# Reordering of the pipeline's early steps 4 and 5 (value projection, attention, transposes of the quantised activations), with two PSUM evacuations moved to the Vector engine, and rebalanced work in the kernel's tail

A Trainium2 kernel in Tile, reviewed for correctness before it was run.

## The reference

~~~python
import numpy as np
import jax
import jax.numpy as jnp
def _softmax(x, axis=-1):
    return jax.nn.softmax(x, axis=axis)
def _gelu(x):
    return jax.nn.gelu(x, approximate=True)
def _silu(x):
    return jax.nn.silu(x)
def _sigmoid(x):
    return jax.nn.sigmoid(x)
def _layernorm(x, axis=-1, eps=1e-05):
    m = jnp.mean(x, axis=axis, keepdims=True)
    v = jnp.var(x, axis=axis, keepdims=True)
    return (x - m) / jnp.sqrt(v + eps)
def _scatter_add(tgt, idx, src, axis=0):
    return tgt.at[idx].add(src)
def _segment_sum(src, seg, n):
    return jax.ops.segment_sum(src, seg, n)
kernel_name = 'mk_seq_preln_d1_jaxref_r4_64e654'
def setup_inputs(seed: int=0):
    np.random.seed(seed)
    _w = jnp.asarray
    def _L0_attn_setup():
        import jax, jax.numpy as jnp
        import numpy as np
        GAMMA = 0.9
        SCALE_BASE = 512.0
        def _xpos(x, downscale=False):
            B, L, D = x.shape
            half = D // 2
            scale_vec = (jnp.arange(0, D, 2, dtype=jnp.float32) + 0.4 * D) / (1.4 * D)
            power = jnp.arange(L, dtype=jnp.float32) / SCALE_BASE
            scale = scale_vec[None, :] ** power[:, None]
            if downscale:
                scale = 1.0 / scale
            inv_freq = 1.0 / 10000.0 ** (jnp.arange(half, dtype=jnp.float32) / half)
            sinusoid = jnp.arange(L, dtype=jnp.float32)[:, None] * inv_freq[None, :]
            sin = jnp.repeat(jnp.sin(sinusoid) * scale, 2, axis=-1)
            cos = jnp.repeat(jnp.cos(sinusoid) * scale, 2, axis=-1)
            x_even = x[..., 0::2]
            x_odd = x[..., 1::2]
            rot = jnp.stack((-x_odd, x_even), axis=-1).reshape(x.shape)
            return x * cos + rot * sin
        def _get_D(seq_len):
            n = jnp.arange(seq_len, dtype=jnp.float32)[:, None]
            m = jnp.arange(seq_len, dtype=jnp.float32)[None, :]
            D = GAMMA ** jnp.abs(n - m)
            return D
        key = jax.random.key(seed)
        k1, k2, k3, k4 = jax.random.split(key, 4)
        B, L, H, Dh = (8, 512, 256, 256)
        X = jax.random.normal(k1, (B, L, H), dtype=jnp.float32)
        W_Q = jax.random.normal(k2, (H, Dh), dtype=jnp.float32) / H
        W_K = jax.random.normal(k3, (H, Dh), dtype=jnp.float32) / H
        W_V = jax.random.normal(k4, (H, Dh), dtype=jnp.float32) / H
        return {'X': X, 'W_Q': W_Q, 'W_K': W_K, 'W_V': W_V}
    _L0_attn_in = _L0_attn_setup()
    def _L0_ffn_setup():
        import jax, jax.numpy as jnp
        import numpy as np
        BLOCK = 16
        _GRID = jnp.array([0.0, 0.5, 1.0, 1.5, 2.0, 3.0, 4.0, 6.0], dtype=jnp.float32)
        _MID = jnp.array([0.25, 0.75, 1.25, 1.75, 2.5, 3.5, 5.0], dtype=jnp.float32)
        def fp4_quant_dequant(x):
            shape = x.shape
            xb = x.reshape(shape[:-1] + (shape[-1] // BLOCK, BLOCK))
            scale = jnp.max(jnp.abs(xb), axis=-1, keepdims=True) / 6.0
            scale = jnp.maximum(scale, jnp.float32(1e-12))
            xn = xb / scale
            idx = jnp.searchsorted(_MID, jnp.abs(xn))
            q = _GRID[idx] * jnp.sign(xn) * scale
            return q.reshape(shape)
        def fp4_linear(x, w):
            xq = fp4_quant_dequant(x)
            wq = fp4_quant_dequant(w)
            return jnp.einsum('bsk,nk->bsn', xq, wq)
        key = jax.random.key(seed)
        k1, k2, k3, k4 = jax.random.split(key, 4)
        H, I = (256, 704)
        x = jax.random.normal(k1, (4, 1024, H), dtype=jnp.float32)
        w_gate = jax.random.normal(k2, (I, H), dtype=jnp.float32) * 0.02
        w_up = jax.random.normal(k3, (I, H), dtype=jnp.float32) * 0.02
        w_down = jax.random.normal(k4, (H, I), dtype=jnp.float32) * 0.02
        return {'x': x, 'w_gate': w_gate, 'w_up': w_up, 'w_down': w_down}
    _L0_ffn_in = _L0_ffn_setup()
    _d = {'L0_attn_X': _L0_attn_in['X'], 'L0_attn_W_Q': _L0_attn_in['W_Q'], 'L0_attn_W_K': _L0_attn_in['W_K'], 'L0_attn_W_V': _L0_attn_in['W_V'], 'L0_ffn_w_gate': _L0_ffn_in['w_gate'], 'L0_ffn_w_up': _L0_ffn_in['w_up'], 'L0_ffn_w_down': _L0_ffn_in['w_down']}
    _x0 = _d['L0_attn_X']
    _d['L0_attn_X'] = jax.random.normal(jax.random.fold_in(jax.random.key(seed), 1), (8, 2048, 256), dtype=_x0.dtype)
    del _x0
    return _d
def reference(L0_attn_X, L0_attn_W_Q, L0_attn_W_K, L0_attn_W_V, L0_ffn_w_gate, L0_ffn_w_up, L0_ffn_w_down):
    def _L0_attn_ref(X, W_Q, W_K, W_V):
        import jax, jax.numpy as jnp
        import numpy as np
        GAMMA = 0.9
        SCALE_BASE = 512.0
        def _xpos(x, downscale=False):
            B, L, D = x.shape
            half = D // 2
            scale_vec = (jnp.arange(0, D, 2, dtype=jnp.float32) + 0.4 * D) / (1.4 * D)
            power = jnp.arange(L, dtype=jnp.float32) / SCALE_BASE
            scale = scale_vec[None, :] ** power[:, None]
            if downscale:
                scale = 1.0 / scale
            inv_freq = 1.0 / 10000.0 ** (jnp.arange(half, dtype=jnp.float32) / half)
            sinusoid = jnp.arange(L, dtype=jnp.float32)[:, None] * inv_freq[None, :]
            sin = jnp.repeat(jnp.sin(sinusoid) * scale, 2, axis=-1)
            cos = jnp.repeat(jnp.cos(sinusoid) * scale, 2, axis=-1)
            x_even = x[..., 0::2]
            x_odd = x[..., 1::2]
            rot = jnp.stack((-x_odd, x_even), axis=-1).reshape(x.shape)
            return x * cos + rot * sin
        def _get_D(seq_len):
            n = jnp.arange(seq_len, dtype=jnp.float32)[:, None]
            m = jnp.arange(seq_len, dtype=jnp.float32)[None, :]
            D = GAMMA ** jnp.abs(n - m)
            return D
        B, L, H = X.shape
        D = _get_D(L)
        Q = _xpos(X @ W_Q)
        K = _xpos(X @ W_K, downscale=True)
        V = X @ W_V
        scores = jnp.einsum('bqd,bkd->bqk', Q, K)
        p_attn = jax.nn.softmax(scores, axis=-1)
        p_attn = p_attn * D[None, :, :]
        return jnp.einsum('bqk,bkv->bqv', p_attn, V)
    def _L0_ffn_ref(x, w_gate, w_up, w_down):
        import jax, jax.numpy as jnp
        import numpy as np
        BLOCK = 16
        _GRID = jnp.array([0.0, 0.5, 1.0, 1.5, 2.0, 3.0, 4.0, 6.0], dtype=jnp.float32)
        _MID = jnp.array([0.25, 0.75, 1.25, 1.75, 2.5, 3.5, 5.0], dtype=jnp.float32)
        def fp4_quant_dequant(x):
            shape = x.shape
            xb = x.reshape(shape[:-1] + (shape[-1] // BLOCK, BLOCK))
            scale = jnp.max(jnp.abs(xb), axis=-1, keepdims=True) / 6.0
            scale = jnp.maximum(scale, jnp.float32(1e-12))
            xn = xb / scale
            idx = jnp.searchsorted(_MID, jnp.abs(xn))
            q = _GRID[idx] * jnp.sign(xn) * scale
            return q.reshape(shape)
        def fp4_linear(x, w):
            xq = fp4_quant_dequant(x)
            wq = fp4_quant_dequant(w)
            return jnp.einsum('bsk,nk->bsn', xq, wq)
        gate = fp4_linear(x, w_gate)
        y = fp4_linear(x, w_up)
        h = jax.nn.silu(gate) * y
        return fp4_linear(h, w_down)
    x = L0_attn_X
    x = x + _L0_attn_ref(_layernorm(x, axis=-1), L0_attn_W_Q, L0_attn_W_K, L0_attn_W_V)
    x = x + _L0_ffn_ref(_layernorm(x, axis=-1), L0_ffn_w_gate, L0_ffn_w_up, L0_ffn_w_down)
    return x
_drawn_inputs = setup_inputs
def setup_inputs(seed=0):
    import zlib
    import numpy as np
    out = dict(_drawn_inputs(seed))
    spreads = {}
    factors = {'L0_attn_W_Q': 25.63, 'L0_attn_W_K': 25.721, 'L0_attn_W_V': 24.952}
    for name, (base, spread) in spreads.items():
        noise = np.random.default_rng([zlib.crc32(name.encode()), seed]).standard_normal(out[name].shape)
        drawn = base * np.exp(spread * noise) if base else spread * noise
        out[name] = jnp.asarray(drawn.astype(out[name].dtype))
    for name, factor in factors.items():
        out[name] = (out[name] * factor).astype(out[name].dtype)
    return out
~~~

## The kernel before

This version passed the check below.

~~~python
from contextlib import ExitStack
import concourse.bass as bass
import concourse.tile as tile
from concourse import mybir
from concourse._compat import with_exitstack
from concourse.bass import ts
from concourse.masks import make_identity
F32 = mybir.dt.float32
I32 = mybir.dt.int32
AF = mybir.ActivationFunctionType
ALU = mybir.AluOpType
AX = mybir.AxisListType
P = 128
GROUP = 512
BPG = GROUP // P
BAND = 7
SQ = 32
NSQ = P // SQ
QBLK = 16
HALF = 8
EPS = 1e-5
SIXTH = 1.0 / 6.0
SHRINK = -0.75 * 2.0**-24
LEAST = 6e-12
EXPONENT = 0x7F800000
STEPS = 1.5 * 2.0**22
@with_exitstack
def preln_xpos_retention_fp4_ffn_kernel(
    ctx: ExitStack,
    tc: tile.TileContext,
    x: bass.AP,
    w_q: bass.AP,
    w_k: bass.AP,
    w_v: bass.AP,
    w_gate: bass.AP,
    w_up: bass.AP,
    w_down: bass.AP,
    rope: bass.AP,
    decay: bass.AP,
    out: bass.AP,
):
    nc = tc.nc
    B, L, H = x.shape
    F = w_gate.shape[0]
    HC = H // P
    NB = L // P
    NG = L // GROUP
    FH = F // 2
    FC = -(-F // P)
    cpool = ctx.enter_context(tc.tile_pool(name="consts", bufs=1))
    act_p = ctx.enter_context(tc.tile_pool(name="acts", bufs=4))
    prob_p = ctx.enter_context(tc.tile_pool(name="probs", bufs=2))
    ffn_p = ctx.enter_context(tc.tile_pool(name="ffn", bufs=2))
    small = ctx.enter_context(tc.tile_pool(name="small", bufs=4))
    dram = ctx.enter_context(tc.tile_pool(name="dram", bufs=4, space=bass.MemoryType.DRAM))
    ps_s = ctx.enter_context(tc.tile_pool(name="ps_s", bufs=3, space=bass.MemoryType.PSUM))
    ps_m = ctx.enter_context(tc.tile_pool(name="ps_m", bufs=2, space=bass.MemoryType.PSUM))
    ctx.enter_context(tc.manual_schedule())
    groups, tables, residual = {}, {}, {}
    def load_group(k):
        if k < B * NG:
            b, g = divmod(k, NG)
            xt = act_p.tile([P, BPG, H], F32, tag="x", bufs=2, name=f"x_{k}")
            src = x[b, g * GROUP : (g + 1) * GROUP, :].rearrange("(c p) d -> p c d", p=P)
            at_once = BPG if k else 1
            for c in range(0, BPG, at_once):
                nc.sync.dma_start(xt[:, c : c + at_once, :], src[:, c : c + at_once, :])
            groups[k] = xt
    EARLY = ([("q", 1), ("q", 2)], [("v", 3), ("q", 3)])
    def parts(n):
        name = ("v0", "v1", "k", "q")[n % BPG]
        k = NG + n // BPG - (name[0] == "v")
        regular = [(name, k)] if NG <= k < B * NG else []
        if n == BPG - 2:
            regular.append(("q", k))
        elif n == BPG - 1:
            regular = []
        return (EARLY[n] if n < len(EARLY) else []) + regular
    ROWS = {"q": 0, "k": 2}
    rotations = [("k", 0), ("q", 0)] + [("k", g) for g in range(1, NG)]
    rotations += [p for n in range(B * NB) for p in parts(n) if p[0] in ROWS]
    to_load = iter(rotations)
    def load_tables():
        for name, k in to_load:
            at = slice(k % NG * GROUP, (k % NG + 1) * GROUP)
            t = act_p.tile([P, 2, GROUP], F32, tag="rope", bufs=2, name=f"rope_{name}{k}")
            row = ROWS[name]
            nc.sync.dma_start(t, rope[row : row + 2, :, at].rearrange("t p l -> p t l"))
            tables[k, name] = t
            return
    def load_residual(n):
        b, i = divmod(n, NB)
        t = act_p.tile([P, H], F32, tag="xr", bufs=2, name=f"xr_{n}")
        nc.sync.dma_start(t, x[b, ts(i, P), :])
        residual[n] = t
    load_group(0)
    ident = cpool.tile([P, P], F32, name="ident")
    make_identity(nc, ident)
    def keep_busy(times, t):
        for j in range(times):
            nc.tensor.transpose(t[:, j % HALF, :], ident, ident)
    keep_busy(3 * HALF, ps_s.tile([P, HALF, P], F32, tag="s", name="idle"))
    plus_steps = cpool.tile([P, 1], F32, name="plus_steps")
    minus_steps = cpool.tile([P, 1], F32, name="minus_steps")
    nc.gpsimd.memset(plus_steps, STEPS / 4)
    nc.gpsimd.memset(minus_steps, -STEPS / 4)
    neg_half = cpool.tile([P, BPG], F32, name="neg_half")
    nc.gpsimd.memset(neg_half, -0.5)
    w_pair = {}
    raw_pair = {}
    def load_pair(name, src):
        raw = prob_p.tile([P, 2 * GROUP], F32, tag="p", bufs=2, name=f"w{name}_raw")[:, : HC * H]
        raw = raw.rearrange("p (c d) -> p c d", c=HC)
        nc.sync.dma_start(raw, src.rearrange("(c p) d -> p c d", p=P))
        raw_pair[name] = raw
    def separate(name):
        t = cpool.tile([P, HC, 2, H // 2], F32, name=f"w{name}_pair")
        for half in range(2):
            nc.scalar.copy(t[:, :, half, :], raw_pair[name][:, :, half::2])
        w_pair[name] = t
    load_pair("k", w_k)
    load_pair("q", w_q)
    load_group(1)
    wv_sb = cpool.tile([P, HC, H], F32, name="wv_sb")
    decay_sb = cpool.tile([P, 2 * BAND + 1, P], F32, name="decay_sb")
    wg_t = cpool.tile([P, HC, F], F32, name="wg_t")
    wu_t = cpool.tile([P, HC, F], F32, name="wu_t")
    wd_t = cpool.tile([P, FC, H], F32, name="wd_t")
    nc.gpsimd.memset(wd_t[: FC * P - F, FC - 1, :], 0.0)
    def layernorm_scale(mv, n, name):
        r = small.tile([P, BPG], F32, tag="rstd", name=f"rstd_{name}")
        nc.vector.tensor_scalar(r[:, :n], mv[:, :n, 1], EPS, None, ALU.add)
        nc.gpsimd.tensor_tensor(r[:, :n], r[:, :n], neg_half[:, :n], ALU.pow)
        return r
    def block_scales(amax, y, res, scale, inv):
        nc.vector.tensor_scalar(y, amax, LEAST, -4.0 * SIXTH, ALU.max, ALU.mult)
        nc.vector.scalar_tensor_tensor(res, amax, LEAST, y, ALU.max, ALU.add)
        nc.vector.scalar_tensor_tensor(res, y, 0.5, res, ALU.mult, ALU.add)
        nc.vector.scalar_tensor_tensor(scale, res, -4.0 * SIXTH, y, ALU.mult, ALU.add)
        nc.vector.reciprocal(inv, scale)
        return scale, inv
    class Fp4:
        def __init__(self, t, rows, n, name, big=None, scratch=None, wide_on=None):
            nb = n // QBLK
            self.rows, self.n, self.nb, self.name = rows, n, nb, name
            self.v = t[:rows, :n]
            self.v3 = self.v.rearrange("p (k e) -> p k e", e=QBLK)
            self.big, self.scratch, self.wide_on = big, scratch, wide_on or nc.gpsimd
        def small(self, tag, bufs=2):
            if self.scratch is not None:
                t, self.scratch = self.scratch[:, : self.nb], self.scratch[:, self.nb :]
                return t
            t = small.tile([P, F // QBLK], F32, tag=tag, bufs=bufs, name=f"{tag}_{self.name}")
            return t[: self.rows, : self.nb]
        def largest(self):
            self.amax = self.small("amax")
            nc.vector.tensor_reduce(self.amax, self.v3, AX.X, ALU.max, apply_absolute_value=True)
        def normalize(self, on=None):
            self.over_scale(*self.scales(), on)
        def scales(self):
            parts = self.small("sixth"), self.small("res"), self.small("scale", bufs=3)
            return block_scales(self.amax, *parts, self.small("inv"))
        def over_scale(self, scale, inv, on=None):
            self.scale = scale
            (on or self.wide_on).tensor_tensor(self.v3, self.v3, self.wide(inv), ALU.mult)
        def wide(self, t):
            return t.unsqueeze(2).broadcast_to([self.rows, self.nb, QBLK])
        def round(self, pieces=None, last_on=None):
            self.prepare()
            self.settle(pieces, last_on)
        def prepare(self, steps_on_scalar=False):
            v = self.v
            big = self.big
            if big is None:
                big = ffn_p.tile([P, F], F32, tag="big", name=f"big_{self.name}")
            big = big[: self.rows, : self.n]
            nc.vector.scalar_tensor_tensor(v, v, SHRINK, v, ALU.mult, ALU.add)
            nc.vector.tensor_scalar(
                big.bitcast(I32), v.bitcast(I32), EXPONENT, None, ALU.bitwise_and
            )
            if steps_on_scalar:
                nc.scalar.activation(big, big, AF.Relu, bias=minus_steps[: self.rows], scale=STEPS)
                nc.scalar.activation(big, big, AF.Identity, bias=plus_steps[: self.rows])
            else:
                nc.vector.tensor_scalar(big, big, STEPS, STEPS / 4, ALU.mult, ALU.max)
            self.steps = big
        def settle(self, pieces=None, last_on=None, on=None):
            on = on or self.wide_on
            wide = self.wide(self.scale)
            for k in pieces or [slice(0, self.nb)]:
                at = slice(k.start * QBLK, k.stop * QBLK)
                v, big = self.v[:, at], self.steps[:, at]
                on.tensor_tensor(v, v, big, ALU.add)
                on.tensor_tensor(v, v, big, ALU.subtract)
                (last_on or on).tensor_tensor(
                    self.v3[:, k], self.v3[:, k], wide[:, k], ALU.mult
                )
    def turn(dst, pieces, name, tag):
        n = sum(src.shape[-1] for src in pieces) // NSQ
        sq = prob_p.tile([P, dst.shape[-1]], F32, tag=tag, bufs=1, name=f"sq_{name}")
        sq = sq[:, : NSQ * n].rearrange("p (c f) -> p c f", c=NSQ)
        at = 0
        for src in pieces:
            w = src.shape[-1] // NSQ
            nc.vector.transpose(
                sq[:, :, at : at + w].rearrange("p c (k i) -> p k c i", i=SQ),
                src.rearrange("p (k c i) -> p k c i", c=NSQ, i=SQ),
            )
            at += w
        there = dram.tile([NSQ, SQ, NSQ, n], F32, tag=f"turn_{n}", name=f"there_{name}")
        nc.scalar.dma_start(there.rearrange("a i c f -> (a i) c f"), sq)
        dst = dst[:, : NSQ * n].rearrange("p (a f) -> p a f", a=NSQ)
        for c in range(NSQ):
            nc.sync.dma_start(dst[ts(c, SQ)], there[:, :, c, :].rearrange("a i f -> i a f"))
    def in_runs(t):
        return t.rearrange("p (a c i) -> p c a i", a=NSQ, i=SQ)
    LAST = (FC - 1) * P - (F - P)
    FULL = F // P
    REST = F - FULL * P
    weight_rows, weight_fp4, scratch = {}, {}, {}
    def hold_ffn_weights():
        for name in "gu":
            weight_rows[name] = act_p.tile(
                [P, FULL - 1, H], F32, tag="kt", bufs=2 * NG, name=f"w{name}_rows"
            )
        whole = act_p.tile([P, 2 * GROUP], F32, tag="kt", bufs=2 * NG, name="wgu_rows")
        weight_rows["r"] = whole[:, : 3 * H].rearrange("p (c k) -> p c k", c=3)
        scratch["r"] = whole[:, 3 * H :]
        big = act_p.tile([P, 2 * GROUP], F32, tag="kt", bufs=2 * NG, name="wbig")
        for c in range(HC):
            whole = act_p.tile([P, BPG * H], F32, tag="vt", bufs=6, name=f"wd_rows{c}")
            weight_rows["d", c] = whole[:, :F]
            scratch["gu"[c]] = whole[:, F:]
        for key in "gur":
            raw = weight_rows[key].rearrange("p c k -> p (c k)")
            weight_fp4[key] = Fp4(raw, P, raw.shape[-1], f"w{key}", big, scratch[key])
        for c in range(HC):
            weight_fp4["d", c] = Fp4(weight_rows["d", c], P, F, f"wd{c}", big)
    def load_ffn_weights(key):
        if key in ("g", "u"):
            src = {"g": w_gate, "u": w_up}[key]
            nc.sync.dma_start(
                weight_rows[key], src[: (FULL - 1) * P, :].rearrange("(c p) k -> p c k", p=P)
            )
        elif key == "r":
            raw = weight_rows[key]
            for c, src in enumerate((w_gate, w_up)):
                nc.sync.dma_start(raw[:, c, :], src[(FULL - 1) * P : FULL * P, :])
                nc.sync.dma_start(raw[c * REST : (c + 1) * REST, 2, :], src[FULL * P :, :])
        else:
            nc.sync.dma_start(weight_rows[key], w_down[ts(key[1], P), :])
    def turn_ffn_weights(key):
        raw = weight_rows.pop(key)
        if key[0] == "d":
            cols, per = ts(key[1], P), FC // 2
            for first in range(0, FC, per):
                pt = ps_m.tile([P, per, P], F32, tag="m", name=f"pt_wd_{first}")
                for fc in range(first, first + per):
                    at = min(fc * P, F - P)
                    nc.tensor.transpose(pt[:, fc - first, :], raw[:, at : at + P], ident)
                whole = min(per, FC - 1 - first)
                nc.scalar.copy(wd_t[:, first : first + whole, cols], pt[:, :whole, :])
                if whole < per:
                    nc.scalar.copy(wd_t[LAST:, FC - 1, cols], pt[LAST:, per - 1, :])
            return
        n = raw.shape[1]
        if key == "r":
            pts = []
            for hc in range(HC):
                pt = ps_m.tile([P, n, P], F32, tag="m", name=f"pt_wr_{hc}")
                for c in range(n):
                    nc.tensor.transpose(pt[:, c, :], raw[:, c, ts(hc, P)], ident)
                pts.append(pt)
            for c, dst in enumerate((wg_t, wu_t)):
                for hc, pt in enumerate(pts):
                    nc.scalar.copy(dst[:, hc, (FULL - 1) * P : FULL * P], pt[:, c, :])
                    nc.scalar.copy(dst[:, hc, FULL * P :], pt[:, 2, c * REST : (c + 1) * REST])
            return
        pt = ps_s.tile([P, 2 * GROUP], F32, tag="s", name=f"pt_w{key[0]}")
        pt = pt[:, : HC * n * P].rearrange("p (h c r) -> p h c r", h=HC, c=n)
        for hc in range(HC):
            for c in range(n):
                nc.tensor.transpose(pt[:, hc, c, :], raw[:, c, ts(hc, P)], ident)
        dst = {"g": wg_t, "u": wu_t}[key]
        nc.scalar.copy(dst[:, :, : n * P].rearrange("p h (c r) -> p h c r", c=n), pt)
    def scale_weights(key):
        weight_fp4[key].largest()
        weight_fp4[key].normalize()
    def round_weights(key):
        weight_fp4[key].round()
    def prepare_weights(key):
        weight_fp4[key].prepare()
    def settle_weights(key):
        weight_fp4[key].settle(on=nc.vector)
    down_max = small.tile([P, HC * (F // QBLK)], F32, tag="amax_wd", bufs=1, name="amax_wd")
    def largest_down(_):
        for c in range(HC):
            nc.vector.tensor_reduce(
                down_max[:, ts(c, F // QBLK)],
                weight_fp4["d", c].v3,
                AX.X,
                ALU.max,
                apply_absolute_value=True,
            )
    def scale_down(_):
        n = HC * (F // QBLK)
        y, res = (scratch["g"][:, k * n : (k + 1) * n] for k in range(2))
        scale, inv = (scratch["u"][:, k * n : (k + 1) * n] for k in range(2))
        block_scales(down_max, y, res, scale, inv)
        for c in range(HC):
            of = ts(c, F // QBLK)
            weight_fp4["d", c].over_scale(scale[:, of], inv[:, of])
    IN_STEPS = {
        (0, "exponentials"): [(largest_down, "d")],
        (0, "attend"): [(round_weights, "u"), (turn_ffn_weights, "g")],
        (1, "attend"): [(turn_ffn_weights, "u")],
        (1, "residual"): [(scale_down, "d")],
        (2, "maximum"): [(round_weights, "r")],
        (2, "gate"): [(turn_ffn_weights, "r")],
        (3, "exponentials"): [(prepare_weights, ("d", 0))],
        (3, "residual"): [(settle_weights, ("d", 0))],
        (4, "scores"): [(turn_ffn_weights, ("d", 0))],
        (4, "decays"): [(prepare_weights, ("d", 1))],
        (4, "residual"): [(settle_weights, ("d", 1))],
        (5, "scores"): [(turn_ffn_weights, ("d", 1))],
    }
    def weights_in_step(n, place):
        for stage, key in IN_STEPS.pop((n, place), ()):
            stage(key)
    qt, kt, vt = {}, {}, {}
    normed = {}
    def moments(k, blocks=range(BPG)):
        xt, n = groups[k], len(blocks)
        mv = small.tile([P, BPG, 2], F32, tag="mv4", bufs=2, name=f"mv_{k}_{blocks[0]}")
        for j, c in enumerate(blocks):
            st = small.tile([P, 6], F32, tag="st", name=f"st_{k}_{c}")
            nc.vector.bn_stats(st, xt[:, c, :])
            nc.vector.bn_aggr(mv[:, j, :], st)
        normed[k, blocks] = mv
    def deviations(k, blocks=range(BPG)):
        mv = normed[k, blocks]
        normed[k, blocks] = (mv, layernorm_scale(mv, len(blocks), f"a{k}_{blocks[0]}"))
    def statistics(k, blocks=range(BPG)):
        moments(k, blocks)
        deviations(k, blocks)
    def normalize(k, blocks=range(BPG)):
        xt, (mv, rstd) = groups[k], normed.pop((k, blocks))
        for j, c in enumerate(blocks):
            nc.vector.tensor_scalar(
                xt[:, c, :], xt[:, c, :], mv[:, j, 0:1], rstd[:, j : j + 1], ALU.subtract, ALU.mult
            )
    def normalize_on_scalar(k, blocks=range(BPG)):
        xt, (mv, rstd) = groups[k], normed.pop((k, blocks))
        minus = small.tile([P, BPG], F32, tag="minus", bufs=2, name=f"minus_{k}")
        nc.scalar.mul(minus, mv[:, :, 0], -1.0)
        for c in blocks:
            nc.scalar.activation(xt[:, c, :], xt[:, c, :], AF.Identity, bias=minus[:, c : c + 1])
        for c in blocks:
            nc.scalar.mul(xt[:, c, :], xt[:, c, :], rstd[:, c : c + 1])
    def turn_x(k):
        if k < NG or k == NG + 1:
            xt, normed[k] = groups.pop(k), []
            n, pool, tag = (BPG, ps_s, "s") if 0 < k < NG else (BPG // 2, ps_m, "m")
            for first in range(0, BPG, n):
                xn_t = act_p.tile([P, n, HC, P], F32, tag="xn_t", bufs=3, name=f"xnt_{k}_{first}")
                pt = pool.tile([P, n, HC, P], F32, tag=tag, name=f"pt_x_{k}_{first}")
                for c in range(n):
                    for hc in range(HC):
                        nc.tensor.transpose(pt[:, c, hc, :], xt[:, first + c, ts(hc, P)], ident)
                if first and not k:
                    nc.vector.tensor_copy(xn_t, pt)
                else:
                    for c in range(0, n, 2):
                        nc.scalar.copy(xn_t[:, c : c + 2], pt[:, c : c + 2])
                normed[k].append(xn_t)
            load_group(k + 2)
        else:
            xt = groups[k].rearrange("p c d -> p (c d)")
            turn(xt, [xt], f"x{k}", "sq")
    def keep_x(k):
        xt = groups.pop(k).rearrange("p c d -> p (c d)")
        xn_t = act_p.tile([P, BPG, HC, P], F32, tag="xn_t", bufs=3, name=f"xnt_{k}")
        nc.scalar.copy(
            xn_t.rearrange("p b h (a i) -> p (b h) a i", a=NSQ), in_runs(xt)
        )
        normed[k] = [xn_t]
        load_group(k + 2)
    projected = {}
    def project_rotated(k, name):
        pp = ps_s.tile([P, 2, GROUP], F32, tag="s", name=f"pp_{name}_{k}")
        n = GROUP // len(normed[k])
        for j, xn_t in enumerate(normed[k]):
            for half in range(2):
                for hc in range(HC):
                    nc.tensor.matmul(
                        pp[:, half, ts(j, n)],
                        w_pair[name][:, hc, half, :],
                        xn_t[:, :, hc, :],
                        start=(hc == 0),
                        stop=(hc == HC - 1),
                    )
        projected[k, name] = pp
    ROTATED = {"k": (kt, 2 * NG), "q": (qt, NG + 1)}
    def rotate(k, name):
        dst, bufs = ROTATED[name]
        pp, table = projected.pop((k, name)), tables.pop((k, name))
        t = act_p.tile([P, 2, GROUP], F32, tag=f"{name}t", bufs=bufs, name=f"{name}t_{k}")
        rots = []
        for half in range(2):
            rot = act_p.tile([P, GROUP], F32, tag="rot", bufs=3, name=f"rot_{name}{half}_{k}")
            nc.vector.tensor_tensor(t[:, half, :], pp[:, half, :], table[:, 0, :], ALU.mult)
            nc.vector.tensor_tensor(rot, pp[:, 1 - half, :], table[:, 1, :], ALU.mult)
            rots.append(rot)
        dst[divmod(k, NG)] = t
        def sums():
            for half, op in enumerate((ALU.subtract, ALU.add)):
                nc.gpsimd.tensor_tensor(t[:, half, :], t[:, half, :], rots[half], op)
        return sums
    HALVES = {"v": range(BPG), "v0": range(BPG // 2), "v1": range(BPG // 2, BPG)}
    def project_v(k, name="v"):
        xn_t, blocks = normed[k], HALVES[name]
        n = BPG // len(xn_t)
        pv = ps_s.tile([P, len(blocks), H], F32, tag="s", name=f"p{name}_{k}")
        for j, c in enumerate(blocks):
            for hc in range(HC):
                nc.tensor.matmul(
                    pv[:, j, :],
                    xn_t[c // n][:, c % n, hc, :],
                    wv_sb[:, hc, :],
                    start=(hc == 0),
                    stop=(hc == HC - 1),
                )
        projected[k, name] = pv
    def keep_v(k, name="v"):
        blocks, at = HALVES[name], divmod(k, NG)
        if blocks[0] == 0:
            vt[at] = act_p.tile([P, BPG, H], F32, tag="vt", bufs=6, name=f"v_{k}")
        nc.scalar.copy(vt[at][:, blocks[0] : blocks[-1] + 1, :], projected.pop((k, name)))
    total = B * NB
    raw_scores, prob = {}, {}
    def scores(n, half):
        b, i = divmod(n, NB)
        q = qt[b, i // BPG]
        ps = ps_s.tile([P, 2, GROUP], F32, tag="s", name=f"s_{n}_{half}")
        for dc in range(2):
            for j in range(2):
                nc.tensor.matmul(
                    ps[:, j, :],
                    q[:, dc, ts(i % BPG, P)],
                    kt[b, half * 2 + j][:, dc, :],
                    start=(dc == 0),
                    stop=(dc == 1),
                )
        raw_scores[n, half] = ps
    def maximum(n, half):
        if half == 0:
            raw_scores[n] = small.tile([P, 2], F32, tag="m2", name=f"m2_{n}")
        nc.vector.tensor_reduce(
            raw_scores[n][:, half : half + 1], raw_scores[n, half], AX.XY, ALU.max
        )
        if half == 1:
            nmax = small.tile([P, 1], F32, tag="nmax", name=f"nmax_{n}")
            nc.vector.tensor_reduce(nmax, raw_scores[n], AX.X, ALU.max, negate=True)
            raw_scores[n] = nmax
    def keys_of(n, half):
        i = n % NB
        return range(max(half * HALF, i - BAND), min(half * HALF + HALF - 1, i + BAND) + 1)
    exps, turned = {}, {}
    def exponentials(n):
        nmax = raw_scores.pop(n)
        sums = small.tile([P, 2], F32, tag="sums", name=f"sums_{n}")
        exps[n] = []
        for half in range(2):
            pr = prob_p.tile([P, 2 * GROUP], F32, tag="p", bufs=2, name=f"p_{n}_{half}")
            nc.scalar.activation(
                pr,
                raw_scores.pop((n, half)).rearrange("p j k -> p (j k)"),
                AF.Exp,
                bias=nmax,
                accum_out=sums[:, half : half + 1],
            )
            keys = keys_of(n, half)
            if keys:
                at = (keys[0] - half * HALF) * P
                exps[n].append(pr[:, at : at + len(keys) * P])
        rs = small.tile([P, 1], F32, tag="rs", name=f"rs_{n}")
        nc.scalar.activation(rs, sums[:, 0:1], AF.Identity, bias=sums[:, 1:2])
        prob[n] = rs
    def turn_p(n):
        pieces = exps.pop(n)
        if n == total - 1:
            pt = ps_s.tile([P, HALF, P], F32, tag="s", name=f"pt_p_{n}")
            (pr,) = pieces
            for j in range(pr.shape[-1] // P):
                nc.tensor.transpose(pt[:, j, :], pr[:, ts(j, P)], ident)
            turned[n] = pt.rearrange("p k (a i) -> p k a i", a=NSQ)
        else:
            runs = prob_p.tile([P, (2 * BAND + 1) * P], F32, tag="runs", bufs=1, name=f"runs_{n}")
            turn(runs, pieces, f"p{n}", "sq")
            turned[n] = in_runs(runs[:, : len(band(n)) * P])
    mid = {}
    def band(n):
        return [k for half in range(2) for k in keys_of(n, half)]
    ends_of = {}
    def whole(n):
        return BAND <= n % NB < NB - BAND
    def join_values(n):
        b, i = divmod(n, NB)
        v = small.tile([P, H], F32, tag="v_ends", bufs=1, name=f"v_ends_{n}")
        for k, half in ((i - BAND, slice(P // 2, P)), (i + BAND, slice(0, P // 2))):
            nc.scalar.copy(v[half], vt[b, k // BPG][half, k % BPG, :])
        ends_of[n] = v
    def decay_blocks(p_t, pt, at, of, w, d, rows=slice(0, P)):
        nc.vector.tensor_tensor(
            p_t[rows, at : at + w, :].rearrange("p k (a i) -> p k a i", a=NSQ),
            pt[rows, of : of + w],
            decay_sb[rows, d + BAND : d + BAND + w, :].rearrange("p k (a i) -> p k a i", a=NSQ),
            ALU.mult,
        )
    def decays(n):
        keys, pt = band(n), turned[n]
        p_t = prob_p.tile([P, 2 * BAND + 1, P], F32, tag="p_t", bufs=1, name=f"p_t_{n}")
        d0, first, last = keys[0] - n % NB, 0, len(keys)
        if whole(n):
            first, last = 1, last - 1
        for c in range(first, last, BPG):
            decay_blocks(p_t, pt, c, c, min(BPG, last - c), d0 + c)
        if whole(n):
            decay_blocks(p_t, pt, 0, 0, 1, -BAND, slice(P // 2, P))
            decay_blocks(p_t, pt, 0, 2 * BAND, 1, BAND, slice(0, P // 2))
        turned[n] = p_t
    attended = {}
    def attend(n):
        b, i = divmod(n, NB)
        po = ps_m.tile([P, H], F32, tag="m", name=f"o_{n}")
        keys, p_t = band(n), turned.pop(n)
        values = [(j, vt[b, k // BPG][:, k % BPG, :]) for j, k in enumerate(keys)]
        if whole(n):
            values = values[1:-1] + [(0, ends_of.pop(n))]
        for j, v in values:
            nc.tensor.matmul(
                po, p_t[:, j, :], v, start=(j == values[0][0]), stop=(j == values[-1][0])
            )
        attended[n] = po
    def inverse_sum(n):
        nc.vector.reciprocal(prob[n], prob[n])
    normal = {}
    def add_residual(n):
        if n < total - 1:
            x1 = ffn_p.tile([P, H], F32, tag="x1", bufs=5, name=f"x1_{n}")
        else:
            x1 = prob_p.tile([P, H], F32, tag="sq_x", bufs=1, name=f"x1_{n}")
        nc.vector.scalar_tensor_tensor(
            x1, attended.pop(n), prob.pop(n), residual.pop(n), ALU.mult, ALU.add
        )
        st = small.tile([P, 6], F32, tag="st", name=f"st2_{n}")
        mv = small.tile([P, 1, 2], F32, tag="mv1", bufs=2, name=f"mv2_{n}")
        nc.vector.bn_stats(st, x1)
        nc.vector.bn_aggr(mv[:, 0, :], st)
        normal[n] = (x1, mv, layernorm_scale(mv, 1, f"f{n}"))
    def normal_scales(n):
        x1, mv, rstd = normal.pop(n)
        xq = ffn_p.tile([P, H], F32, tag="xq", name=f"xq_{n}")
        if n != total - 2:
            nc.vector.tensor_scalar(xq, x1, mv[:, 0, 0:1], rstd[:, 0:1], ALU.subtract, ALU.mult)
        else:
            minus = small.tile([P, BPG], F32, tag="minus", bufs=2, name=f"minus_x{n}")
            nc.scalar.mul(minus[:, :1], mv[:, 0, 0:1], -1.0)
            nc.scalar.activation(xq, x1, AF.Identity, bias=minus[:, 0:1])
            nc.scalar.mul(xq, xq, rstd[:, 0:1])
        q = Fp4(xq, P, H, f"x{n}", wide_on=nc.vector if n == total - 1 else None)
        q.largest()
        q.normalize()
        mid[n] = (x1, xq, q)
    hid = {}
    def turn_xq(n):
        xq = mid[n][1]
        if n < 4 or n >= total - 2:
            pt = ps_m.tile([P, HC, P], F32, tag="m", name=f"pt_xq_{n}")
            for hc in range(HC):
                nc.tensor.transpose(pt[:, hc, :], xq[:, ts(hc, P)], ident)
            keep_xq(n, pt.rearrange("p c (a i) -> p c a i", a=NSQ))
        else:
            turn(xq, [xq], f"xq{n}", "sq_x")
    def keep_xq(n, src=None):
        x1, xq, _ = mid[n]
        if n < total - 1:
            xq_t = ffn_p.tile([P, HC, P], F32, tag="xq_t", bufs=1, name=f"xq_t_{n}")
        else:
            xq_t = act_p.tile([P, HC, P], F32, tag="xr", bufs=2, name=f"xq_t_{n}")
        nc.scalar.copy(
            xq_t.rearrange("p c (a i) -> p c a i", a=NSQ), in_runs(xq) if src is None else src
        )
        mid[n] = (x1, xq_t)
    gated = {}
    def gate_up(n, between=None):
        x1, xq_t = mid.pop(n)
        pss = [ps_s.tile([P, 2, GROUP], F32, tag="s", name=f"gate_{n}")]
        def products(which, halves=range(2)):
            for hc in range(HC):
                for half in halves:
                    nc.tensor.matmul(
                        pss[which][:, half, :FH],
                        xq_t[:, hc, :],
                        (wg_t, wu_t)[which][:, hc, ts(half, FH)],
                        start=(hc == 0),
                        stop=(hc == HC - 1),
                    )
        products(0, range(2 if n else 1))
        pss.append(ps_s.tile([P, 2, GROUP], F32, tag="s", name=f"up_{n}"))
        if n == 0:
            products(1, range(1))
        if between:
            between()
        if n == 0:
            products(0, range(1, 2))
            products(1, range(1, 2))
        else:
            products(1)
        pss = [ps[:, :, :FH] for ps in pss]
        if n < total - 1:
            h = ffn_p.tile([P, FC * P], F32, tag="h", name=f"h_{n}")
        else:
            h = prob_p.tile([P, 2 * GROUP], F32, tag="p", bufs=2, name=f"h_{n}")
        nc.scalar.activation(h[:, :F].rearrange("p (j f) -> p j f", j=2), pss[0], AF.Silu)
        gated[n] = (x1, h, pss[1])
    def hidden(n):
        x1, h, up = gated.pop(n)
        h2 = h[:, :F].rearrange("p (j f) -> p j f", j=2)
        nc.vector.tensor_tensor(h2, up, h2, ALU.mult)
        hid[n] = (x1, h, Fp4(h, P, F, f"h{n}", wide_on=nc.vector if n >= total - 3 else None))
    def turn_h(n):
        h = hid[n][1]
        if n < 2 or n >= total - 4:
            at_once = FC // 2 if n < 2 else BPG if n == total - 1 else FC
            for f in range(0, FC, at_once):
                pool, tag = (ps_m, "m") if n < 2 else (ps_s, "s")
                chunks = range(f, min(f + at_once, FC))
                pt = pool.tile([P, len(chunks), P], F32, tag=tag, name=f"pt_h_{n}_{f}")
                for fc in chunks:
                    at = min(fc * P, F - P)
                    nc.tensor.transpose(pt[:, fc - f, :], h[:, at : at + P], ident)
                keep_h(n, pt.rearrange("p c (a i) -> p c a i", a=NSQ), slice(f, chunks.stop))
        else:
            turn(h, [h[:, : (FC - 1) * P], h[:, F - P : F]], f"h{n}", "sq_h")
    def keep_h(n, src=None, chunks=slice(0, FC)):
        x1, h, h_t = hid[n]
        if chunks.start == 0:
            h_t = ffn_p.tile([P, FC, P], F32, tag="h_t", name=f"h_t_{n}")
        nc.scalar.copy(
            h_t[:, chunks].rearrange("p c (a i) -> p c a i", a=NSQ),
            in_runs(h) if src is None else src,
        )
        hid[n] = (x1, h, h_t)
    def down(n):
        x1, _, h_t = hid.pop(n)
        pd = ps_m.tile([P, H], F32, tag="m", name=f"d_{n}")
        pairs = [(h_t[:, fc, :], wd_t[:, fc, :]) for fc in range(FC)]
        if z - 5 < n < z:
            pairs.insert(0, (ident, x1))
        for j, (lhs, rhs) in enumerate(pairs):
            nc.tensor.matmul(pd, lhs, rhs, start=(j == 0), stop=(j == len(pairs) - 1))
        hid[n] = (x1, pd)
    def finish(n):
        b, i = divmod(n, NB)
        x1, pd = hid.pop(n)
        if z - 5 < n < z:
            nc.scalar.copy(x1, pd)
        else:
            nc.vector.tensor_tensor(x1, pd, x1, ALU.add)
        nc.sync.dma_start(out[b, ts(i, P), :], x1)
    hold_ffn_weights()
    load_tables()
    load_ffn_weights("g")
    pairs = [range(c, c + 2) for c in range(0, BPG, 2)]
    for blocks in pairs:
        statistics(0, blocks)
    for blocks in pairs:
        normalize(0, blocks)
    separate("k")
    turn_x(0)
    separate("q")
    load_tables()
    nc.sync.dma_start(wv_sb, w_v.rearrange("(c p) d -> p c d", p=P))
    load_ffn_weights("u")
    statistics(1)
    normalize_on_scalar(1)
    for g in range(NG):
        project_rotated(g, "k")
        if g == 0:
            project_rotated(g, "q")
        rotate(g, "k")()
        if g == 0:
            scale_weights("g")
        if g + 1 < NG:
            turn_x(g + 1)
        load_tables()
        if g == 0:
            statistics(2)
            normalize_on_scalar(2)
            rotate(g, "q")()
            load_tables()
            scale_weights("u")
            statistics(3)
            load_ffn_weights("r")
            load_ffn_weights(("d", 0))
            load_ffn_weights(("d", 1))
            nc.sync.dma_start(decay_sb, decay)
        if g == 1:
            normalize_on_scalar(3)
        if g + 1 < NG:
            project_v(g)
            keep_v(g)
        if g == 1:
            scale_weights("r")
        if g == 2:
            moments(NG)
    deviations(NG)
    round_weights("g")
    kept = []
    late_sums = []
    def step(n):
        on = lambda d: 0 <= n - d
        k = NG + n // BPG
        turn_group = (n in (1, BPG + 1) or n % BPG == 0 and n > BPG) and k < B * NG
        load_residual(n)
        scores(n, 0)
        if on(3) and n not in (4, 5, 6):
            hidden(n - 3)
        if n == 2:
            maximum(n, 0)
        if n == 4:
            decays(n - 1)
        if on(2):
            mid[n - 2][2].round()
        if n == 3:
            for sums in late_sums:
                sums()
            decays(n - 1)
        if on(3):
            hid[n - 3][2].largest()
        if n != 2:
            maximum(n, 0)
        if n == BPG + 2:
            turn_x(k)
        scores(n, 1)
        weights_in_step(n, "scores")
        if n in (4, 5):
            turn_h(n - 4)
        if n == 3:
            turn_xq(n - 2)
        if on(3):
            hid[n - 3][2].normalize()
        if n > 5:
            turn_xq(n - 2)
        if n == 2:
            keep_x(kept.pop())
        maximum(n, 1)
        weights_in_step(n, "maximum")
        exponentials(n)
        values = [(g, name) for g, name in ((g, name) for name, g in parts(n)) if name not in ROWS]
        rotated = [(name, g) for name, g in parts(n) if name in ROWS]
        if n == 0:
            normalize_on_scalar(NG)
        elif n == 1:
            turn_p(n)
        elif n == 2:
            attend(n - 1)
            inverse_sum(n - 1)
            add_residual(n - 1)
            project_rotated(rotated[0][1], rotated[0][0])
            turn_xq(n - 2)
            turn_p(n)
            project_rotated(rotated[1][1], rotated[1][0])
            rotate(rotated[0][1], rotated[0][0])()
            late_sums.append(rotate(rotated[1][1], rotated[1][0]))
            load_tables()
            load_tables()
            normal_scales(n - 1)
            gate_up(n - 2, between=lambda: weights_in_step(n, "gate"))
            return
        if n > 5:
            keep_xq(n - 2)
            keep_h(n - 4)
        for g in kept:
            keep_x(g)
        kept.clear()
        weights_in_step(n, "exponentials")
        for g, name in values:
            project_v(g, name)
        for name, g in rotated:
            project_rotated(g, name)
        for g, name in values:
            keep_v(g, name)
        if on(1) and n not in (3, 4):
            decays(n - 1)
        if n == 1:
            for name, g in rotated:
                rotate(g, name)()
            turn_x(k)
            kept.append(k)
        elif turn_group:
            if n == BPG + 1:
                statistics(k)
            normalize_on_scalar(k)
        weights_in_step(n, "decays")
        if on(3):
            hid[n - 3][2].round()
        if on(5):
            down(n - 5)
        if n in (4, 5):
            attend(n - 1)
            turn_xq(n - 2)
        if n > 2:
            turn_p(n)
        if n != 1:
            for name, g in rotated:
                rotate(g, name)()
        if (n == BPG + 2 or n > 2 * BPG and n % BPG == 1) and k + 1 < B * NG:
            statistics(k + 1)
        if n == 0:
            turn_p(n)
        if on(1) and n not in (4, 5):
            attend(n - 1)
        if whole(n):
            join_values(n)
        weights_in_step(n, "attend")
        for name, g in rotated:
            load_tables()
        if on(5):
            finish(n - 5)
        if on(1):
            inverse_sum(n - 1)
            add_residual(n - 1)
        weights_in_step(n, "residual")
        silu_first = n <= BPG + 1 or n > total - NB + 1
        if on(2) and silu_first:
            gate_up(n - 2)
        if n in (3, 4, 5):
            hidden(n - 2)
        if n > 4:
            turn_h(n - 3)
        if turn_group and n > BPG + 1:
            turn_x(k)
            kept.append(k)
        if n == 1:
            decays(n)
        if on(1):
            normal_scales(n - 1)
        if on(2) and not silu_first:
            gate_up(n - 2)
    z = total - 1
    for n in range(z):
        step(n)
    load_residual(z)
    scores(z, 0)
    hidden(z - 3)
    mid[z - 2][2].round()
    hid[z - 3][2].largest()
    maximum(z, 0)
    scores(z, 1)
    decays(z - 1)
    turn_xq(z - 2)
    maximum(z, 1)
    exponentials(z)
    keep_xq(z - 2)
    keep_h(z - 4)
    hid[z - 3][2].normalize()
    attend(z - 1)
    inverse_sum(z - 1)
    add_residual(z - 1)
    down(z - 5)
    turn_p(z)
    hid[z - 3][2].round()
    decays(z)
    inverse_sum(z)
    attend(z)
    normal_scales(z - 1)
    finish(z - 5)
    gate_up(z - 2)
    add_residual(z)
    mid[z - 1][2].round()
    down(z - 4)
    turn_xq(z - 1)
    finish(z - 4)
    turn_h(z - 3)
    normal_scales(z)
    mid[z][2].round(last_on=nc.gpsimd)
    gate_up(z - 1, between=lambda: turn_xq(z))
    hidden(z - 2)
    hid[z - 2][2].largest()
    hid[z - 2][2].normalize()
    hid[z - 2][2].prepare(steps_on_scalar=True)
    gate_up(z)
    hidden(z - 1)
    hid[z - 1][2].largest()
    hid[z - 2][2].settle(last_on=nc.gpsimd)
    hid[z - 1][2].normalize(on=nc.gpsimd)
    down(z - 3)
    finish(z - 3)
    hidden(z)
    hid[z][2].largest()
    turn_h(z - 2)
    hid[z - 1][2].prepare(steps_on_scalar=True)
    idle = ps_s.tile([P, HALF, P], F32, tag="s", name="idle_end")
    down(z - 2)
    finish(z - 2)
    keep_busy(HALF, idle)
    last_scales = hid[z][2].scales()
    hid[z - 1][2].settle()
    turn_h(z - 1)
    hid[z][2].over_scale(*last_scales)
    down(z - 1)
    finish(z - 1)
    most = GROUP // QBLK
    hid[z][2].round(pieces=[slice(0, most), slice(most, F // QBLK)])
    turn_h(z)
    down(z)
    finish(z)
def _rope_tables(np, L, D):
    f4 = np.float32
    half = D // 2
    at = np.arange(L, dtype=f4)
    base = ((np.arange(0, D, 2, dtype=f4) + f4(0.4 * D)) / f4(1.4 * D)).astype(np.float64)
    power = (at / f4(512.0)).astype(np.float64)
    scale = (base[:, None] ** power[None, :]).astype(f4)
    expo = (np.arange(half, dtype=f4) / f4(half)).astype(np.float64)
    inv_freq = f4(1.0) / (10000.0**expo).astype(f4)
    angle = (inv_freq[:, None] * at[None, :]).astype(np.float64)
    cos, sin = np.cos(angle).astype(f4), np.sin(angle).astype(f4)
    inverse = f4(1.0) / scale
    return np.ascontiguousarray(np.stack([cos * scale, sin * scale, cos * inverse, sin * inverse]))
def _decay_blocks(np):
    at = np.arange(P)
    away = np.arange(-BAND, BAND + 1) * P
    d = np.abs(away[None, :, None] + at[:, None, None] - at[None, None, :])
    return (np.float64(np.float32(0.9)) ** d).astype(np.float32)
_INS = [
    "L0_attn_X", "L0_attn_W_Q", "L0_attn_W_K", "L0_attn_W_V",
    "L0_ffn_w_gate", "L0_ffn_w_up", "L0_ffn_w_down",
]
def kernel(**inputs):
    import numpy as _np
    import concourse.bacc as _bacc
    from concourse.bass_utils import run_bass_kernel_spmd as _run
    nc = _bacc.Bacc("TRN2", target_bir_lowering=False, num_devices=1)
    given = {name: _np.ascontiguousarray(inputs[name]) for name in _INS}
    shape = given["L0_attn_X"].shape
    given["rope"] = _rope_tables(_np, shape[1], shape[2])
    given["decay"] = _decay_blocks(_np)
    arrays, args = {}, []
    for name, a in given.items():
        arrays[f"in_{name}_dram"] = a
        args.append(
            nc.dram_tensor(f"in_{name}_dram", a.shape, mybir.dt.from_np(a.dtype), kind="ExternalInput").ap()
        )
    args.append(nc.dram_tensor("out_0_dram", shape, F32, kind="ExternalOutput").ap())
    with tile.TileContext(nc) as tc:
        preln_xpos_retention_fp4_ffn_kernel(tc, *args)
    r = _run(nc, [arrays], core_ids=[0])
    return r.results[0]["out_0_dram"]
~~~

## The change

The change fills gaps in the ramp-up steps 4 and 5. The value projection is issued right after the scores so that TensorE has work during the softmax, and attention, the FFN activation transpose and (in step 5) the first down projection come before the rounding work. The transposed activations of blocks 2 and 3 leave PSUM through the Vector engine, which takes load off ScalarE. In the tail, the last rounding multiply of block z-2 stays on the Vector engine, the last block is normalised in one go, and more filler transposes keep TensorE busy.

~~~diff
--- before.py
+++ after.py
@@ -578,18 +578,19 @@
         if n < 4 or n >= total - 2:
             pt = ps_m.tile([P, HC, P], F32, tag="m", name=f"pt_xq_{n}")
             for hc in range(HC):
                 nc.tensor.transpose(pt[:, hc, :], xq[:, ts(hc, P)], ident)
-            keep_xq(n, pt.rearrange("p c (a i) -> p c a i", a=NSQ))
+            on_vector = n in (2, 3)
+            keep_xq(n, pt.rearrange("p c (a i) -> p c a i", a=NSQ), on_vector)
         else:
             turn(xq, [xq], f"xq{n}", "sq_x")
-    def keep_xq(n, src=None):
+    def keep_xq(n, src=None, on_vector=False):
         x1, xq, _ = mid[n]
         if n < total - 1:
             xq_t = ffn_p.tile([P, HC, P], F32, tag="xq_t", bufs=1, name=f"xq_t_{n}")
         else:
             xq_t = act_p.tile([P, HC, P], F32, tag="xr", bufs=2, name=f"xq_t_{n}")
-        nc.scalar.copy(
+        (nc.vector.tensor_copy if on_vector else nc.scalar.copy)(
             xq_t.rearrange("p c (a i) -> p c a i", a=NSQ), in_runs(xq) if src is None else src
         )
         mid[n] = (x1, xq_t)
     gated = {}
@@ -744,23 +745,25 @@
         if n == BPG + 2:
             turn_x(k)
         scores(n, 1)
         weights_in_step(n, "scores")
-        if n in (4, 5):
-            turn_h(n - 4)
+        values = [(g, name) for name, g in parts(n) if name not in ROWS]
+        rotated = [(name, g) for name, g in parts(n) if name in ROWS]
         if n == 3:
             turn_xq(n - 2)
-        if on(3):
+        if n in (4, 5):
+            for g, name in values:
+                project_v(g, name)
+            turn_h(n - 4)
+        elif on(3):
             hid[n - 3][2].normalize()
         if n > 5:
             turn_xq(n - 2)
         if n == 2:
             keep_x(kept.pop())
         maximum(n, 1)
         weights_in_step(n, "maximum")
         exponentials(n)
-        values = [(g, name) for g, name in ((g, name) for name, g in parts(n)) if name not in ROWS]
-        rotated = [(name, g) for name, g in parts(n) if name in ROWS]
         if n == 0:
             normalize_on_scalar(NG)
         elif n == 1:
             turn_p(n)
@@ -785,15 +788,23 @@
         for g in kept:
             keep_x(g)
         kept.clear()
         weights_in_step(n, "exponentials")
-        for g, name in values:
-            project_v(g, name)
+        if n in (4, 5):
+            if n == 5:
+                decays(n - 1)
+                down(n - 5)
+            attend(n - 1)
+            hid[n - 3][2].normalize()
+            turn_xq(n - 2)
+        else:
+            for g, name in values:
+                project_v(g, name)
         for name, g in rotated:
             project_rotated(g, name)
         for g, name in values:
             keep_v(g, name)
-        if on(1) and n not in (3, 4):
+        if on(1) and n not in (3, 4, 5):
             decays(n - 1)
         if n == 1:
             for name, g in rotated:
                 rotate(g, name)()
@@ -805,13 +816,10 @@
             normalize_on_scalar(k)
         weights_in_step(n, "decays")
         if on(3):
             hid[n - 3][2].round()
-        if on(5):
+        if n > 5:
             down(n - 5)
-        if n in (4, 5):
-            attend(n - 1)
-            turn_xq(n - 2)
         if n > 2:
             turn_p(n)
         if n != 1:
             for name, g in rotated:
@@ -893,9 +901,9 @@
     hid[z - 2][2].prepare(steps_on_scalar=True)
     gate_up(z)
     hidden(z - 1)
     hid[z - 1][2].largest()
-    hid[z - 2][2].settle(last_on=nc.gpsimd)
+    hid[z - 2][2].settle()
     hid[z - 1][2].normalize(on=nc.gpsimd)
     down(z - 3)
     finish(z - 3)
     hidden(z)
@@ -904,15 +912,15 @@
     hid[z - 1][2].prepare(steps_on_scalar=True)
     idle = ps_s.tile([P, HALF, P], F32, tag="s", name="idle_end")
     down(z - 2)
     finish(z - 2)
-    keep_busy(HALF, idle)
-    last_scales = hid[z][2].scales()
+    keep_busy(3 * HALF, idle)
+    hid[z][2].normalize()
     hid[z - 1][2].settle()
     turn_h(z - 1)
-    hid[z][2].over_scale(*last_scales)
     down(z - 1)
     finish(z - 1)
+    keep_busy(HALF // 2, idle)
     most = GROUP // QBLK
     hid[z][2].round(pieces=[slice(0, most), slice(most, F // QBLK)])
     turn_h(z)
     down(z)
~~~

## The check

The check is the build for the chip, then a run in the instruction-level simulator with its race detector on. The run must end, and the outputs must be finite and agree with the reference within bounds. The ways it can end:

A. it passes
B. a data race: two accesses to the same memory (SBUF, PSUM or DRAM) that nothing orders, a PSUM bank conflict among them
C. a semaphore race: a wait that different increments can meet, or an increment or clear that is not ordered with a wait and can change what the wait sees
D. deadlock or hang: instructions wait on each other for ever, whether the build finds the cycle, the simulator stops, or the run times out
E. NaN or inf turns up in an output or on the way
F. wrong values: finite, but they differ from the reference by more than the check allows
G. a read of memory that was never written or still holds another tile's data, or an access out of bounds
H. the build refuses the kernel: no space, an operand or instruction that the hardware rules do not allow, or a check of the builder such as low-precision accumulation
I. the chip stops the program with an error

## The review, before the run

The kernel runs under `tc.manual_schedule()`, so each engine's written order is taken as binding. Semaphores are generated. The main risk is therefore slots: a first write that waits for a release standing behind it on the same engine.

**PSUM budget.** `ps_s` has 3 slots of 2 banks and `ps_m` has 2 slots of 1 bank. That is all 8 banks, so tag `m` holds two live tiles.

**Tag `s`, steps 4 and 5.** Live tiles are the two score halves plus `pv` from the earlier `project_v`, three in all. `up` of the previous block was freed by `hidden(n - 2)` at the end of the step before. The next `s` tile is `gate_`, after `exponentials` and `keep_v`. Safe.

**Tag `m`, step 4.**
- `turn_ffn_weights(("d", 0))` and `turn_h(0)` use transient tiles that ScalarE empties.
- `attend(3)` holds one slot until `add_residual(3)`.
- `turn_xq(2)` takes the other slot, and `nc.vector.tensor_copy` empties it.
- `down` does not run in this step. Safe.

**Tag `m`, step 5.** The new order is `decays(4)`, `down(0)`, `attend(4)`, `hid[2][2].normalize()`, `turn_xq(3)`.
- `down(0)` writes `d_0`. Its only reader is `nc.vector.tensor_tensor(x1, pd, x1, ALU.add)` in `finish(0)`, much later in the step.
- `attend(4)` writes `o_4`. Its only reader is the Vector `scalar_tensor_tensor` in `add_residual(4)`, later still.
- `turn_xq(3)` needs a third `m` tile, `pt_xq_3`. Its transposes must wait for `finish(0)` or `add_residual(4)`.
- `on_vector = n in (2, 3)` puts the copy out of `pt_xq_3` on the Vector engine. In written order it stands ahead of both releasing instructions.

This closes a cycle. The copy waits for the transposes, the transposes wait for a slot, the slot waits for `finish(0)` or `add_residual(4)`, and both stand behind the copy in the Vector stream. The Trainium skill's PSUM page says the VectorE queue is strict FIFO, so the chip would not step round it either.

The old version also had three `m` tiles here (`down(0)`, `attend(4)`, `turn_xq(3)`). There the copy was `nc.scalar.copy`. The Vector engine did not wait for it and went through `round`, `turn_p(5)` and on to `finish(0)`, which released `d_0`. So the old pass shows that slots may wait across engines. It does not show that the order within one engine may change. The one escape is a scheduler that lifts `finish(0)` over the blocked copy despite the manual schedule.

**Other checks.**
- `p_t`, one slot: `attend(3)` in step 4 precedes `decays(4)` in step 5. Safe.
- `xq_t`, one slot: `gate_up(2)` in step 4 reads the old tile before `keep_xq(3)`. Safe.
- `vt`: `keep_v(4, "v0")` still follows the transposes that release `wd_rows0`. Safe.
- State: `hid[n-3]` is still an `Fp4` at the moved `normalize`, because `turn_h(n - 4)` replaces only the entry one block older. `hid[0]` holds `h_t` before `down(0)`, and `wd_t` is complete after the step 5 "scores" stage. Safe.
- `amax`, `inv` and `scale`: no extra allocation falls between `largest` and the moved `normalize`. Safe.
- The vector copy has matching 4-D fp32 patterns, PSUM to SBUF, which is legal. Values do not change.
- Tail: `settle()` and `normalize()` for blocks z-2 and z run on the Vector engine with the same arithmetic. `idle` occupies one of three `s` slots until its last filler, before `turn_h(z)`. Safe.
- `values` and `rotated` are only computed earlier in the step, and `parts(n)` is pure. Safe.

Least trusted place: `turn_xq(3)` in step 5, with its Vector copy behind two unreleased `m` tiles.

A 0.20, B 0.01, C 0.01, D 0.73, E 0.005, F 0.02, G 0.01, H 0.01, I 0.005.

Forecast: D

## The result

The version deadlocked.

~~~text
DeadlockException: Deadlock detected!
Tile pt_xq_3_1224 (needed by I-1225, InstMatmult from kernel.py::581) is waiting for a slot of tag 'm' of pool 'ps_m' (bufs=2); all of that tag's slots are held by d_0_1194, o_4_1201.
If the tiles on a line above must be live at the same time, raise bufs= for their tag or give some of them another tag.
  line 966, in kernel: with tile.TileContext(nc) as tc:
~~~

## The repair

A later version passed the same check. Against the failing version:

~~~diff
--- before.py
+++ after.py
@@ -795,6 +795,8 @@
                 down(n - 5)
             attend(n - 1)
             hid[n - 3][2].normalize()
+            if n == 5:
+                finish(n - 5)
             turn_xq(n - 2)
         else:
             for g, name in values:
@@ -835,7 +837,7 @@
         weights_in_step(n, "attend")
         for name, g in rotated:
             load_tables()
-        if on(5):
+        if n > 5:
             finish(n - 5)
         if on(1):
             inverse_sum(n - 1)
~~~

## Which parts matter

Each of these was run through the same check:

- only the part of the repair at lines 838 to 838 (from `if on(5):`) of the failing version: produced NaN or inf ("output 0 (8, 2048, 256): relative error nan (under 2e-2 is asked for); farthest at (0, 0, 0): nan for -2.406369924545288; 32768 of 4194304 elements are not finite")

## Why

The deadlock closes in step 5, on the two slots of PSUM tag `m`, between TensorE and the Vector engine.

**Code order in step 5.** The new block runs `decays(n - 1)`, `down(n - 5)`, `attend(n - 1)`, `hid[n - 3][2].normalize()` and `turn_xq(n - 2)`. `finish(n - 5)` and `add_residual(n - 1)` come further down.

1. `down(0)` first writes `d_0` and takes one slot. Its only reader is `nc.vector.tensor_tensor(x1, pd, x1, ALU.add)` in `finish(0)`.
2. `attend(4)` first writes `o_4` and takes the other slot. Its only reader is the Vector `scalar_tensor_tensor` in `add_residual(4)`.
3. `turn_xq(3)` wants a third tile. Its `nc.tensor.transpose(pt[:, hc, :], xq[:, ts(hc, P)], ident)` is line 581, the line the message names, and waits for a slot.
4. `on_vector = n in (2, 3)` puts the copy out of that tile on the Vector engine. The copy cannot run before the transposes.
5. In the Vector stream, `finish(0)` and `add_residual(4)` stand after that copy, so neither holder is released.

The transposes wait for a release, the release waits behind the copy, and the copy waits for the transposes. The message names this waiter, `pt_xq_3`, and these holders, `d_0` and `o_4`.

Step 4 escapes because `down` does not run there: `o_3` and `pt_xq_2` fit in two slots.

The old order also put `down(0)`, `attend(4)` and `turn_xq(3)` before `finish(0)`, and it passed. Its copy was on ScalarE, so the Vector engine could reach `finish(0)` and free `d_0`. The move of the copy for block 3 to Vector is therefore the decisive line. By the same reading, that move in the old order would lock too (not run).

**The repair.** The added lines `if n == 5:` and `finish(n - 5)` put the Vector read of `d_0` ahead of `turn_xq(3)`. `finish(0)` needs the result of `down(0)`, which TensorE issues earlier, and `x1`, which Vector wrote in an earlier step. It then frees a slot, the transposes run, and the Vector copy follows. The tiles live together are now `o_4` and `pt_xq_3`, which fit. This is a cure: the order of release changes and the arithmetic does not.

The other part, `if n > 5:`, only stops `finish(0)` from being called a second time. Run alone, it drops `finish(0)` altogether. The build then got past the deadlock and the run ended with 32768 non-finite elements, the farthest reported at (0, 0, 0). That is 128 × 256, one block of output never stored. With no `finish(0)`, `d_0` has no reader on Vector and its slot comes free once its matmuls are done. This agrees with `finish(0)` behind the copy being one side of the cycle.

The added early call without the later guard was not run. From the code, the second `hid.pop(n)` would find no entry for block 0.

**Not settled.** Leaving block 3's copy on ScalarE should also break the cycle (not run). More slots for `m` would not fit as the pools stand: three `s` tiles of two banks and two `m` tiles of one already make eight. The tail changes and the early `project_v` are not on the cycle traced above, and the repaired version keeps them and passes. Passing alone would not clear them, since that version keeps the Vector copy too.

## On a chip

The build refuses this version, so nothing reaches a chip. If the same order and slot waits were emitted, the chip would hang: the Trainium skill's page on PSUM says the VectorE queue is strict FIFO, so `finish(0)` could not overtake the blocked copy. This rests on that page and the code, not on a chip run.

## The review in hindsight

The review was right, and it named the waiter and both holders before the run. The deciding step was to list the live `m` tiles of step 5 and then ask which engine releases each: "both stand behind the copy in the Vector stream". Comparing with the old version mattered as well, because the old order already had three `m` tiles. A count alone would have called the old version faulty, and it had passed.

One small slip: in tracing how the old Vector stream reached `finish(0)` past the ScalarE copy, the review named `round` and `turn_p(5)`. In the old order `round`, like `statistics(k)` at `n == BPG + 1`, stands before `turn_xq(3)`, so between that and `finish(0)` the Vector stream has `turn_p(5)`. This does not change the conclusion. The chance kept for a scheduler lifting `finish(0)` over the copy was an open point that the result closed.

## What to carry to other kernels

When a PSUM evacuation moves to another engine, list the tiles of its tag that are live at that point and the engine whose instruction frees each one. If the tag is full, the written order binds, and every freeing instruction stands later than the evacuation in the stream of the evacuating engine, the kernel deadlocks, even though the same tile order passed with the copy on a different engine. Moving one holder's last read ahead of the new tile's first write and evacuation can free the slot without more buffers; check that this read waits for nothing behind the blocked write, and remove the old call in the same edit.
